# A change to a kernel

A Trainium2 kernel in raw Bass. Each change is traced through the code before it is run; then its result is given, and at the end why.

## The inputs

The reference program's inputs, by name, type and shape:

~~~text
x: float32 [256, 512]
src: int32 [4096]
dst: int32 [4096]
edge_weight: float32 [4096]
L0_gnn_weight: float32 [512, 512]
L0_gnn_bias: float32 [512]
L1_gnn_ln_gamma: float32 [512]
L1_gnn_ln_beta: float32 [512]
L1_gnn_cheb_W: float32 [5, 512, 512]
L1_gnn_cheb_b: float32 [512]
L1_gnn_lin_W: float32 [512, 512]
L1_gnn_lin_b: float32 [512]
~~~

## The kernel

This version passes the check below. Parts that the changes do not touch are left out, as marked.

~~~python
from contextlib import ExitStack
import numpy as np
import concourse.bass as bass
import concourse.mybir as mybir
F32 = mybir.dt.float32
F32R = mybir.dt.float32r
BF16 = mybir.dt.bfloat16
I32 = mybir.dt.int32
ALU = mybir.AluOpType
ACT = mybir.ActivationFunctionType
P = 128
N = 256
NH = N // P
E = 4096
EC = E // P
D = 512
# ... lines 17 to 24 stand in the diff
RAW = 2
PIECE = 2
PC = DC // PIECE
def pieces_by(engine):
    pool = {(0, 0), (0, 1), (1, 0), (1, 1)}
    out = [(s, p) for s in range(NW) for p in range(PIECE)]
    return [x for x in out if (x in pool) == (engine == "pool")]
def low_count(s, engine):
    return sum(1 for x in pieces_by(engine) if x[0] <= s)
def build(nc, x, edges, edge_w, w0, wt, cols, rows, out):
    ctx = ExitStack()
    with ctx:
        def sb(name, shape, dt, where=ctx):
            return where.enter_context(nc.sbuf_tensor(name, shape, dt))
        def sem(name):
            return ctx.enter_context(nc.semaphore(name))
        x_sb = sb("x_sb", [P, NH, D], F32)
        x1 = sb("x1", [P, NH, D], F32)
        u = sb("u", [P, NH, D], F32)
        row_bias = sb("row_bias", [P, 3, D], F32)
        col_gb = sb("col_gb", [P, 2, DC], F32)
        t32 = sb("t32", [P, DC, N], F32)
        t_hi = sb("t_hi", [P, DC, N], F32R)
        t_lo = sb("t_lo", [P, DC, N], F32R)
        raw = sb("raw", [P, RAW, DC, D], F32)
        w_hi = [sb(f"w_hi{i}", [P, DC, D], F32R) for i in range(2)]
        w_lo = [sb(f"w_lo{i}", [P, DC, D], F32R) for i in range(2)]
        sup_hi = sb("sup_hi", [P, NH, D], F32R)
        sup_lo = sb("sup_lo", [P, NH, D], F32R)
        adj = sb("adj", [P, NH, N], F32R)
        iota_i = sb("iota_i", [P, N], I32)
        iota = sb("iota", [P, N], BF16)
        eye = sb("eye", [P, P + N], F32)
        ones = sb("ones", [P, P], F32)
        ones_r = sb("ones_r", [P, 2], F32R)
        half_neg = sb("half_neg", [P, NH], F32)
        ed_i = sb("ed_i", [P, 2, EC], I32)
        ed_f = sb("ed_f", [P, 2, EC], F32)
# ... lines 63 to 70 stand in the diff
        deg0 = sb("deg0", [P, NH], F32)
        dn = sb("dn", [P, NH], F32)
        sup_scale = sb("sup_scale", [P, NH], F32)
        degw = sb("degw", [P, NH], F32)
        deg_not = sb("deg_not", [P, NH], F32)
        deg_safe = sb("deg_safe", [P, NH], F32)
        dpow = sb("dpow", [P, NH], F32)
        dinv = sb("dinv", [P, NH], F32)
        dinv_m2 = sb("dinv_m2", [P, NH], F32)
# ... lines 80 to 86 stand in the diff
        a_lo = sb("a_lo", [P, NH, N], F32)
        aw = sb("aw", [P, NH, N], F32)
        diag = sb("diag", [P, NH, P], F32)
        p32 = sb("p32", [P, NH, N], F32)
        p_hi = sb("p_hi", [P, NH, N], F32R)
        p_lo = sb("p_lo", [P, NH, N], F32R)
        b32 = sb("b32", [P, K, NH, D], F32)
# ... lines 94 to 122 stand in the diff
        counted, adj_made, deg_done, deg_copied, dn_made, sscale_made = (sem(n) for n in (
            "counted", "adj_made", "deg_done", "deg_copied", "dn_made", "sscale_made"))
        sup_done, suphi_made, suplo_made, agg_done, x1_made, x1b_made = (sem(n) for n in (
            "sup_done", "suphi_made", "suplo_made", "agg_done", "x1_made", "x1b_made"))
        xn_made, xturned, t32_made, xhi_made, xlo_made = (sem(n) for n in (
            "xn_made", "xturned", "t32_made", "xhi_made", "xlo_made"))
        aw_done, alo_made, aw_made, guard1, guard2, dpow_made, dinv_made, dinv2_made = (sem(n) for n in (
            "aw_done", "alo_made", "aw_made", "guard1", "guard2", "dpow_made", "dinv_made", "dinv2_made"))
        diag_made, bc_done, p32_made, phi_made, plo_made = (sem(n) for n in (
            "diag_made", "bc_done", "p32_made", "phi_made", "plo_made"))
        z_done = sem("z_done")
        y_done = sem("y_done")
        b32_made, bhi_made, blo_made = sem("b32_made"), sem("bhi_made"), sem("blo_made")
        b2c_made, lin_done, xl_made, g_made, leaky_made, res_made = (sem(n) for n in (
            "b2c_made", "lin_done", "xl_made", "g_made", "leaky_made", "res_made"))
# ... lines 138 to 144 stand in the diff
                    sp.wait_ge(whi_made, PIECE * (s - RAW + 1))
                    if low_count(s - RAW, "pool"):
                        sp.wait_ge(wlo_pool, low_count(s - RAW, "pool"))
                    if low_count(s - RAW, "dve"):
                        sp.wait_ge(wlo_dve, low_count(s - RAW, "dve"))
                sp.dma_start(raw[:, s % RAW], src.rearrange("(c p) f -> p c f", p=P)).then_inc(in_w[s % RAW], 16)
                if s == 0:
                    sp.dma_start(row_bias[:], rows).then_inc(in_rows, 16)
                    sp.dma_start(col_gb[:], cols).then_inc(in_cols, 16)
            for h in range(NH):
                sp.wait_ge(res_made, h + 1)
                sp.dma_start(out[h * P:(h + 1) * P, :], res[:, h]).then_inc(out_done, 16)
            sp.wait_ge(out_done, 16 * NH)
        @block.gpsimd
        def _(pool):
            nc.gpsimd.iota(iota_i[:], pattern=[[1, N]], base=0, channel_multiplier=0).then_inc(iota_made, 1)
            nc.gpsimd.memset(eye[:], 0.0).then_inc(eye_clear, 1)
            nc.gpsimd.memset(half_neg[:], -0.5).then_inc(half_made, 1)
            pool.wait_ge(eye_clear, 1)
            nc.gpsimd.affine_select(out=eye[:], in_=eye[:], compare_op=ALU.not_equal, fill=1.0, base=P,
                                    pattern=[[-1, P + N]], channel_multiplier=1).then_inc(eye_made, 1)
            nc.gpsimd.memset(ones[:], 1.0).then_inc(ones_made, 1)
            def low(n):
                s, p = pieces_by("pool")[n]
                part = slice(p * PC, (p + 1) * PC)
                slot = W_SLOT[s]
                pool.wait_ge(whi_made, PIECE * s + p + 1)
                if s == 2:
                    pool.wait_ge(sup_done, NH)
                nc.gpsimd.tensor_tensor(w_lo[slot][:, part], raw[:, s % RAW, part],
                                        w_hi[slot][:, part].bitcast(F32), ALU.subtract).then_inc(wlo_pool, 1)
            pool.wait_ge(half_made, 1)
            pool.wait_ge(ve_made, 1)
            nc.gpsimd.tensor_tensor(rs[:, 0], ve[:, 0], half_neg[:], ALU.pow).then_inc(rs_made, 1)
            low(0)
            low(1)
            pool.wait_ge(in_rows, 16)
            pool.wait_ge(u_made, NH)
            for h in range(NH):
                nc.gpsimd.tensor_tensor(x_sb[:, h], x_sb[:, h], row_bias[:, 0], ALU.add).then_inc(xb_made, 1)
            pool.wait_ge(deg_copied, 1)
# ... lines 186 to 188 left out
            nc.gpsimd.tensor_tensor(sup_scale[:], dn[:], rs[:, 0], ALU.mult).then_inc(sscale_made, 1)
            low(2)
            low(3)
            for h in range(NH):
                pool.wait_ge(ve_made, 2 + h)
                nc.gpsimd.tensor_tensor(rs[:, 1, h:h + 1], ve[:, 1, h:h + 1], half_neg[:, 0:1],
                                        ALU.pow).then_inc(rs_made, 1)
            for h in range(NH):
                pool.wait_ge(u1_made, h + 1)
                nc.gpsimd.tensor_tensor(x1[:, h], x1[:, h], row_bias[:, 2], ALU.add).then_inc(x1b_made, 1)
            pool.wait_ge(guard2, 1)
            nc.gpsimd.tensor_tensor(dpow[:], deg_safe[:], half_neg[:], ALU.pow).then_inc(dpow_made, 1)
            for h in range(NH):
                pool.wait_ge(b32_made, 2 * NH + h + 1)
                nc.gpsimd.tensor_tensor(b32[:, 0, h], b32[:, 2, h], row_bias[:, 1],
# ... lines 204 to 211 stand in the diff
                if s == 2:
                    act.wait_ge(sup_done, NH)
                elif slot >= 2:
                    act.wait_ge(aw_done, NH)
                elif s == 4:
                    act.wait_ge(y_done, NH)
                elif s == 6:
                    act.wait_ge(z_done, 1)
                for p in range(PIECE):
                    part = slice(p * PC, (p + 1) * PC)
                    nc.scalar.activation(w_hi[slot][:, part], raw[:, s % RAW, part], ACT.Copy).then_inc(whi_made, 1)
            def src_group(g):
# ... lines 224 to 263 stand in the diff
            high(6)
        @block.vector
        def _(dve):
            nc.vector.memset(ones_r[:].bitcast(F32), 1.0).then_inc(onesr_made, 1)
            dve.wait_ge(iota_made, 1)
            nc.vector.tensor_copy(iota[:], iota_i[:]).then_inc(iota_cast, 1)
            dve.wait_ge(in_edges, 16)
            nc.vector.tensor_copy(ed_f[:], ed_i[:]).then_inc(edges_cast, 1)
            dve.wait_ge(in_ew, 16)
            nc.vector.tensor_copy(ew_hi[:], ew[:]).then_inc(ew_hi_made, 1)
            dve.wait_ge(ew_hi_made, 1)
            nc.vector.tensor_tensor(ew_lo[:], ew[:], ew_hi[:].bitcast(F32), ALU.subtract).then_inc(ew_ready, 1)
            dve.wait_ge(edges_cast, 1)
            dve.wait_ge(iota_cast, 1)
            def onehot_loop(first, last):
                with dve.Fori(first // GRP, last // GRP) as g:
                    for j in range(GRP):
                        for side in (0, 1):
                            made = nc.vector.tensor_scalar(onehot[:, g * GRP + j, side], iota[:],
# ... lines 283 to 297 stand in the diff
                slot = W_SLOT[s]
# ... lines 299 to 339 stand in the diff
                dve.wait_ge(xb_made, h + 1)
# ... lines 341 to 367 stand in the diff
                    dve.wait_ge(sup_done, NH)
                nc.vector.tensor_copy(t_hi[:, c:c + 2], t32[:, c:c + 2]).then_inc(xhi_made, 1)
# ... lines 370 to 402 stand in the diff
                    for h in range(NH):
                        dve.wait_ge(y_done, NH * i + h + 1)
                        nc.vector.tensor_tensor(b32[:, k, h], z_ps[k][h][:], b32[:, k + 2, h],
                                                ALU.subtract).then_inc(b32_made, 1)
                scale = 0.5 if k == 1 else 1.0
                for h in range(NH):
                    dve.wait_ge(b32_made, NH * i + h + 1)
                    nc.vector.tensor_scalar(hi[:, h], b32[:, k, h], scale, None, ALU.mult).then_inc(bhi_made, 1)
                for h in range(NH):
                    dve.wait_ge(bhi_made, NH * i + h + 1)
# ... lines 413 to 424 stand in the diff
            low(8)
            low(9)
            b_split(3, 1)
            xl = b32[:, 4]
            for h in range(NH):
                dve.wait_ge(lin_done, h + 1)
                dve.wait_ge(x1b_made, h + 1)
                nc.vector.tensor_tensor(xl[:, h], lin_ps[h][:], x1[:, h], ALU.add).then_inc(xl_made, 1)
            for h in range(NH):
                dve.wait_ge(y_done, NH * 4 + h + 1)
                dve.wait_ge(b2c_made, h + 1)
# ... lines 436 to 446 stand in the diff
                for q in range(NH):
                    mm = nc.tensor.matmul(count_ps[q][:, 0:N], onehot[:, c, 1, q * P:(q + 1) * P],
                                          onehot[:, c, 0], start=first, stop=last)
                return mm
            def count_group(g, first=False, last=False):
                for j in range(GRP):
                    pe.wait_ge(onehots, g * GRP + j + 1)
# ... lines 454 to 461 stand in the diff
                for c in range(DC):
# ... lines 463 to 471 stand in the diff
                if low_count(s, "dve"):
                    pe.wait_ge(wlo_dve, low_count(s, "dve"))
            def times_weight(ps, s, h, terms, first, last):
                slot = W_SLOT[s]
                for n, (a, w) in enumerate(terms):
                    for c in range(DC):
                        mm = nc.tensor.matmul(ps[h][:], (t_hi, t_lo)[a][:, c, h * P:(h + 1) * P],
                                              (w_hi, w_lo)[w][slot][:, c],
                                              start=first and n == 0 and c == 0,
                                              stop=last and n == len(terms) - 1 and c == DC - 1)
                return mm
            pe.wait_ge(thi_made, 2)
# ... lines 484 to 489 stand in the diff
                for q in range(NH):
# ... lines 491 to 502 stand in the diff
                        pe.wait_ge(made, q + 1)
# ... lines 504 to 529 stand in the diff
                for c in range(DC):
                    mm = nc.tensor.transpose(t_ps[c // 2][:, (c % 2) * N + h * P:(c % 2) * N + (h + 1) * P],
                                             u[:, h, c * P:(c + 1) * P], eye[:, P:2 * P])
                mm.then_inc(xturned, 1)
            def z_term(s, ps, closes):
                pe.wait_ge(whi_made, PIECE * (s + 1))
                for h in range(NH):
                    times_weight(ps, s, h, [(0, 0), (1, 0)], True, False)
                low_wait(s)
                for h in range(NH):
                    mm = times_weight(ps, s, h, [(0, 1)], False, closes is not None)
                    if closes is not None:
                        mm.then_inc(closes, 1)
                    elif h == NH - 1:
                        mm.then_inc(z_done, 1)
            def propagate(i, k):
                hi, lo = b_hi[(i - 1) % 2], b_lo[(i - 1) % 2]
                for h in range(NH):
                    for n, (pt, bt, made) in enumerate(((p_hi, hi, bhi_made), (p_lo, hi, bhi_made),
                                                        (p_hi, lo, blo_made))):
                        for m in range(NH):
                            pe.wait_ge(made, NH * (i - 1) + m + 1)
                            mm = nc.tensor.matmul(z_ps[k][h][:], pt[:, m, h * P:(h + 1) * P], bt[:, m],
                                                  start=False, stop=n == 2 and m == NH - 1)
                    mm.then_inc(y_done, 1)
# ... lines 555 to 573 stand in the diff
           L1_gnn_cheb_W, L1_gnn_cheb_b, L1_gnn_lin_W, L1_gnn_lin_b):
    import concourse.bacc as bacc
    from concourse.bass_utils import run_bass_kernel_spmd
    a = {k: np.asarray(v) for k, v in locals().items() if k not in ("bacc", "run_bass_kernel_spmd")}
    cheb = a["L1_gnn_cheb_W"]
    arrays = {
        "x": a["x"],
        "edges": np.stack([a["src"].reshape(P, EC), a["dst"].reshape(P, EC)], axis=1),
        "edge_w": a["edge_weight"].reshape(P, EC),
        "w0": a["L0_gnn_weight"],
        "wt": np.stack([cheb[k].T for k in range(K - 1, -1, -1)] + [a["L1_gnn_lin_W"].T]),
        "cols": np.stack([a[n].reshape(DC, P).T for n in ("L1_gnn_ln_gamma", "L1_gnn_ln_beta")], axis=1),
        "rows": np.broadcast_to(np.stack([a["L0_gnn_bias"], a["L1_gnn_cheb_b"], a["L1_gnn_lin_b"]]), (P, 3, D)),
    }
    arrays = {n: np.ascontiguousarray(v) for n, v in arrays.items()}
# ... lines 589 to 591 left out
    aps.append(nc.dram_tensor("out", (N, D), F32, kind="ExternalOutput").ap())
    build(nc, *aps)
    return run_bass_kernel_spmd(nc, [arrays], core_ids=[0]).results[0]["out"]
~~~

## The check

Each version is built for the chip and then run in the instruction-level simulator with its race detector on. The run must end, and the outputs must be finite and agree with the reference within bounds. A version can fail by a data race, a semaphore race, a deadlock, NaN or inf, wrong values, a read of memory that it has not written, or a refusal by the build. The simulator fills memory that was never written with NaN and refuses most reads of bytes that still belong to an earlier tile.

## Change 1, to the kernel above

~~~diff
--- before.py
+++ after.py
@@ -17,8 +17,8 @@
 DC = D // P
 K = 5
 EPS = 1e-5
-GRP = 4
-SR = 2 * GRP
+GRP = 8
+NG = EC // GRP
 NW = 1 + K + 1
 LIN = NW - 1
 W_SLOT = [0, 1, 0, 2, 1, 3, 0]
@@ -63,8 +63,12 @@
         ew = sb("ew", [P, EC], F32)
         ew_hi = sb("ew_hi", [P, EC], F32R)
         ew_lo = sb("ew_lo", [P, EC], F32)
-        stats = sb("stats", [P, 3, NH, 6], F32)
-        mv = sb("mv", [P, 3, NH, 2], F32)
+        x_sum = sb("x_sum", [P, NH], F32)
+        x_nmean = sb("x_nmean", [P, NH], F32)
+        x_sq = sb("x_sq", [P, NH], F32)
+        scratch = sb("scratch", [P, D], F32)
+        stats = sb("stats", [P, 2, NH, 6], F32)
+        mv = sb("mv", [P, 2, NH, 2], F32)
         ve = sb("ve", [P, 2, NH], F32)
         rs = sb("rs", [P, 2, NH], F32)
         eps1 = sb("eps1", [P, NH], F32)
@@ -80,7 +84,7 @@
         edge_mem = ExitStack()
         onehot = sb("onehot", [P, EC, 2, N], BF16, edge_mem)
         wdst = sb("wdst", [P, EC, 2, N], F32R, edge_mem)
-        src_r = sb("src_r", [P, SR, N], F32R, edge_mem)
+        src_r = sb("src_r", [P, 2, GRP, N], F32R, edge_mem)
         edge_mem.close()
         w_hi += [sb(f"w_hi{i}", [P, DC, D], F32R) for i in (2, 3)]
         w_lo += [sb(f"w_lo{i}", [P, DC, D], F32R) for i in (2, 3)]
@@ -94,29 +98,31 @@
         b_hi = [sb(f"b_hi{i}", [P, NH, D], F32R) for i in range(2)]
         b_lo = [sb(f"b_lo{i}", [P, NH, D], F32R) for i in range(2)]
         act_out = sb("act_out", [P, NH, D], F32)
+        leaky = sb("leaky", [P, NH, D], F32)
         res = sb("res", [P, NH, D], F32)
         bank = [ctx.enter_context(nc.psum_tensor(f"bank{i}", [P, D], F32)) for i in range(8)]
         pair_a, pair_b, pair_c, pair_d = (bank[2 * i:2 * i + 2] for i in range(4))
         count_ps, agg_ps = pair_a, pair_a
         t_ps = pair_b
-        sup_ps, aw_ps = pair_c, pair_c
-        deg_ps, bc_ps = pair_d[0], pair_d[1]
+        sup_ps, aw_ps = pair_c, pair_d
+        deg_ps, bc_ps = pair_a[0], pair_c[0]
         z_ps = {4: pair_a, 3: pair_b, 2: pair_d, 1: pair_c, 0: pair_a}
         lin_ps = pair_b
-        in_edges, in_ew, in_x, in_cols, in_rows = (sem(n) for n in (
-            "in_edges", "in_ew", "in_x", "in_cols", "in_rows"))
+        in_edges, in_ew, in_cols, in_rows = (sem(n) for n in ("in_edges", "in_ew", "in_cols", "in_rows"))
+        in_x = [sem(f"in_x{i}") for i in range(NH)]
         in_w = [sem(f"in_w{i}") for i in range(RAW)]
         out_done = sem("out_done")
         iota_made, iota_cast, eye_clear, eye_made, ones_made, onesr_made, half_made = (sem(n) for n in (
             "iota_made", "iota_cast", "eye_clear", "eye_made", "ones_made", "onesr_made", "half_made"))
         edges_cast, ew_hi_made, ew_ready = sem("edges_cast"), sem("ew_hi_made"), sem("ew_ready")
         onehots = sem("onehots")
-        wdsts = sem("wdsts")
+        wdst_hi, wdst_lo = sem("wdst_hi"), sem("wdst_lo")
         srcs = sem("srcs")
         srcs_used = sem("srcs_used")
         stats_made, mv_made, u_made, ve_made, rs_made, eps1_made = (sem(n) for n in (
             "stats_made", "mv_made", "u_made", "ve_made", "rs_made", "eps1_made"))
         xb_made = sem("xb_made")
+        sum_made, mean_made, sq_made = sem("sum_made"), sem("mean_made"), sem("sq_made")
         u1_made = sem("u1_made")
         whi_made, wlo_dve, wlo_pool = sem("whi_made"), sem("wlo_dve"), sem("wlo_pool")
         turned, thi_made, tlo_made = sem("turned"), sem("thi_made"), sem("tlo_made")
@@ -138,7 +144,10 @@
         block = ctx.enter_context(nc.Block())
         @block.sync
         def _(sp):
-            sp.dma_start(x_sb[:], x.rearrange("(h p) d -> p h d", p=P)).then_inc(in_x, 16)
+            sp.dma_start(ed_i[:], edges).then_inc(in_edges, 16)
+            for h in range(NH):
+                sp.dma_start(x_sb[:, h], x[h * P:(h + 1) * P, :]).then_inc(in_x[h], 16)
+            sp.dma_start(ew[:], edge_w).then_inc(in_ew, 16)
             for s in range(NW):
                 src = w0 if s == 0 else wt[s - 1]
                 if s >= RAW:
@@ -204,8 +213,6 @@
                                         ALU.subtract).then_inc(b2c_made, 1)
         @block.scalar
         def _(act):
-            act.dma_start(ed_i[:], edges).then_inc(in_edges, 16)
-            act.dma_start(ew[:], edge_w).then_inc(in_ew, 16)
             def high(s):
                 slot = W_SLOT[s]
                 act.wait_ge(in_w[s % RAW], 16 * (s // RAW + 1))
@@ -224,40 +231,60 @@
                 act.wait_ge(onehots, GRP * (g + 1))
                 if g >= 2:
                     act.wait_ge(srcs_used, g - 1)
-                nc.scalar.activation(src_r[:, (g % 2) * GRP:(g % 2 + 1) * GRP],
-                                     onehot[:, g * GRP:(g + 1) * GRP, 0], ACT.Copy).then_inc(srcs, 1)
+                nc.scalar.activation(src_r[:, g % 2], onehot[:, g * GRP:(g + 1) * GRP, 0], ACT.Copy).then_inc(srcs, 1)
+            def wdst_high(g):
+                for c in range(g * GRP, (g + 1) * GRP):
+                    act.wait_ge(onehots, c + 1)
+                    nc.scalar.activation(wdst[:, c, 0], onehot[:, c, 1], ACT.Copy,
+                                         scale=ew_hi[:, c:c + 1].bitcast(F32)).then_inc(wdst_hi, 1)
+            for h in range(NH):
+                act.wait_ge(in_x[h], 16)
+                nc.scalar.activation(scratch[:], x_sb[:, h], ACT.Copy, accum_out=x_sum[:, h:h + 1]).then_inc(sum_made, 1)
+                act.wait_ge(sum_made, h + 1)
+            for h in range(NH):
+                act.wait_ge(mean_made, h + 1)
+                nc.scalar.activation(u[:, h], x_sb[:, h], ACT.Relu, bias=x_nmean[:, h:h + 1]).then_inc(u_made, 1)
             high(0)
+            for h in range(NH):
+                nc.scalar.activation(scratch[:], x_sb[:, h], ACT.Square, bias=x_nmean[:, h:h + 1],
+                                     accum_out=x_sq[:, h:h + 1]).then_inc(sq_made, 1)
+                act.wait_ge(sq_made, h + 1)
+            act.wait_ge(ew_hi_made, 1)
             for i in range(2):
                 act.wait_ge(turned, NH)
                 nc.scalar.activation(t_hi[:, 2 * i:2 * i + 2], t_ps[i][:].rearrange("p (c n) -> p c n", c=2),
                                      ACT.Copy).then_inc(thi_made, 1)
+            wdst_high(0)
             src_group(0)
-            src_group(1)
+            wdst_high(1)
             for h in range(NH):
                 act.wait_ge(sscale_made, 1)
                 act.wait_ge(sup_done, h + 1)
                 nc.scalar.activation(sup_hi[:, h], sup_ps[h][:], ACT.Copy,
                                      scale=sup_scale[:, h:h + 1]).then_inc(suphi_made, 1)
+            src_group(1)
+            wdst_high(2)
             high(1)
-            for g in range(2, EC // GRP):
-                src_group(g)
+            src_group(2)
+            wdst_high(3)
+            src_group(3)
             act.wait_ge(in_cols, 16)
             act.wait_ge(xturned, NH)
             for c in range(DC):
                 nc.scalar.activation(t32[:, c], t_ps[c // 2][:, (c % 2) * N:(c % 2 + 1) * N], ACT.Identity,
                                      scale=col_gb[:, 0, c:c + 1], bias=col_gb[:, 1, c:c + 1]).then_inc(t32_made, 1)
-            for h in range(NH):
-                act.wait_ge(aw_done, h + 1)
-                nc.scalar.activation(a_lo[:, h], aw_ps[h][:, N:2 * N], ACT.Copy).then_inc(alo_made, 1)
-            high(2)
-            act.wait_ge(p32_made, NH)
-            nc.scalar.activation(p_hi[:], p32[:], ACT.Copy).then_inc(phi_made, 1)
-            high(3)
             def b_copy(i, k):
                 for h in range(NH):
                     act.wait_ge(y_done, NH * i + h + 1)
                     nc.scalar.activation(b32[:, k, h], z_ps[k][h][:], ACT.Copy).then_inc(b32_made, 1)
+            high(2)
             b_copy(0, 4)
+            for h in range(NH):
+                act.wait_ge(aw_done, h + 1)
+                nc.scalar.activation(a_lo[:, h], aw_ps[h][:, N:2 * N], ACT.Copy).then_inc(alo_made, 1)
+            high(3)
+            act.wait_ge(p32_made, NH)
+            nc.scalar.activation(p_hi[:], p32[:], ACT.Copy).then_inc(phi_made, 1)
             high(4)
             b_copy(1, 3)
             high(5)
@@ -283,15 +310,13 @@
                                                            ed_f[:, side, bass.ds(g * GRP + j, 1)], None,
                                                            ALU.is_equal)
                         made.then_inc(onehots, 1)
-            def wdst_loop(first, last):
-                with dve.Fori(first // GRP, last // GRP) as g:
-                    for j in range(GRP):
-                        for part, scale in ((0, ew_hi[:].bitcast(F32)), (1, ew_lo[:])):
-                            made = nc.vector.tensor_scalar(wdst[:, g * GRP + j, part], iota[:],
-                                                           ed_f[:, 1, bass.ds(g * GRP + j, 1)],
-                                                           scale[:, bass.ds(g * GRP + j, 1)],
-                                                           ALU.is_equal, ALU.mult)
-                        made.then_inc(wdsts, 1)
+            def wdst_low(g):
+                chunks = slice(g * GRP, (g + 1) * GRP)
+                dve.wait_ge(ew_ready, 1)
+                dve.wait_ge(onehots, (g + 1) * GRP)
+                nc.vector.tensor_tensor(wdst[:, chunks, 1], onehot[:, chunks, 1],
+                                        ew_lo[:, chunks].unsqueeze(2).broadcast_to([P, GRP, N]),
+                                        ALU.mult).then_inc(wdst_lo, 1)
             def low(n):
                 s, p = pieces_by("dve")[n]
                 part = slice(p * PC, (p + 1) * PC)
@@ -299,41 +324,34 @@
                 dve.wait_ge(whi_made, PIECE * s + p + 1)
                 nc.vector.tensor_tensor(w_lo[slot][:, part], raw[:, s % RAW, part],
                                         w_hi[slot][:, part].bitcast(F32), ALU.subtract).then_inc(wlo_dve, 1)
-            onehot_loop(0, EC // 2)
-            dve.wait_ge(in_x, 16)
-            for h in range(NH):
-                nc.vector.bn_stats(stats[:, 0, h], x_sb[:, h]).then_inc(stats_made, 1)
-            for h in range(NH):
-                dve.wait_ge(stats_made, h + 1)
-                nc.vector.bn_aggr(mv[:, 0, h], stats[:, 0, h]).then_inc(mv_made, 1)
-            for h in range(NH):
-                dve.wait_ge(mv_made, h + 1)
-                nc.vector.tensor_scalar(u[:, h], x_sb[:, h], mv[:, 0, h, 0:1], 0.0,
-                                        ALU.subtract, ALU.max).then_inc(u_made, 1)
-            nc.vector.tensor_scalar(ve[:, 0], mv[:, 0, :, 1], EPS, None, ALU.add).then_inc(ve_made, 1)
-            onehot_loop(EC // 2, EC)
+            for h in range(NH):
+                dve.wait_ge(sum_made, h + 1)
+                nc.vector.tensor_scalar(x_nmean[:, h:h + 1], x_sum[:, h:h + 1], -1.0 / D, None,
+                                        ALU.mult).then_inc(mean_made, 1)
+            onehot_loop(0, 3 * GRP)
             for i in range(2):
                 dve.wait_ge(thi_made, i + 1)
                 nc.vector.tensor_tensor(t_lo[:, 2 * i:2 * i + 2], t_ps[i][:].rearrange("p (c n) -> p c n", c=2),
                                         t_hi[:, 2 * i:2 * i + 2].bitcast(F32), ALU.subtract).then_inc(tlo_made, 1)
+            dve.wait_ge(sq_made, NH)
+            nc.vector.tensor_scalar(ve[:, 0], x_sq[:], 1.0 / D, EPS, ALU.mult, ALU.add).then_inc(ve_made, 1)
+            onehot_loop(3 * GRP, EC)
             dve.wait_ge(eye_made, 1)
             for q in range(NH):
                 dve.wait_ge(counted, 1)
                 nc.vector.scalar_tensor_tensor(out=adj[:, q], in0=count_ps[q][:, 0:N], scalar=1.0,
                                                in1=eye[:, P - q * P:P - q * P + N], op0=ALU.min,
                                                op1=ALU.add).then_inc(adj_made, 1)
-            dve.wait_ge(ew_ready, 1)
-            wdst_loop(0, 4)
             dve.wait_ge(deg_done, 1)
             nc.vector.tensor_copy(deg0[:], deg_ps[:, 0:2 * NH].rearrange("p (h t) -> p h t", t=2)[:, :, 0])\
                 .then_inc(deg_copied, 1)
-            wdst_loop(4, 12)
+            wdst_low(0)
             for h in range(NH):
                 dve.wait_ge(suphi_made, h + 1)
                 nc.vector.scalar_tensor_tensor(out=sup_lo[:, h], in0=sup_ps[h][:], scalar=sup_scale[:, h:h + 1],
                                                in1=sup_hi[:, h].bitcast(F32), op0=ALU.mult,
                                                op1=ALU.subtract).then_inc(suplo_made, 1)
-            wdst_loop(12, 16)
+            wdst_low(1)
             for h in range(NH):
                 dve.wait_ge(agg_done, h + 1)
                 dve.wait_ge(dn_made, 1)
@@ -341,27 +359,26 @@
                 nc.vector.scalar_tensor_tensor(out=x1[:, h], in0=agg_ps[h][:], scalar=dn[:, h:h + 1],
                                                in1=x_sb[:, h], op0=ALU.mult, op1=ALU.add).then_inc(x1_made, 1)
                 dve.wait_ge(x1_made, h + 1)
-                nc.vector.bn_stats(stats[:, 1, h], x1[:, h]).then_inc(stats_made, 1)
-                dve.wait_ge(stats_made, NH + 2 * h + 1)
-                nc.vector.bn_aggr(mv[:, 1, h], stats[:, 1, h]).then_inc(mv_made, 1)
-                dve.wait_ge(mv_made, NH + 2 * h + 1)
-                nc.vector.tensor_scalar(u[:, h], x1[:, h], mv[:, 1, h, 0:1], 0.0,
+                nc.vector.bn_stats(stats[:, 0, h], x1[:, h]).then_inc(stats_made, 1)
+                dve.wait_ge(stats_made, 2 * h + 1)
+                nc.vector.bn_aggr(mv[:, 0, h], stats[:, 0, h]).then_inc(mv_made, 1)
+                dve.wait_ge(mv_made, 2 * h + 1)
+                nc.vector.tensor_scalar(u[:, h], x1[:, h], mv[:, 0, h, 0:1], 0.0,
                                         ALU.subtract, ALU.max).then_inc(u1_made, 1)
-                nc.vector.tensor_scalar(eps1[:, h:h + 1], mv[:, 1, h, 1:2], EPS, EPS,
+                nc.vector.tensor_scalar(eps1[:, h:h + 1], mv[:, 0, h, 1:2], EPS, EPS,
                                         ALU.add, ALU.mult).then_inc(eps1_made, 1)
                 dve.wait_ge(u1_made, h + 1)
-                nc.vector.bn_stats(stats[:, 2, h], u[:, h]).then_inc(stats_made, 1)
-                dve.wait_ge(stats_made, NH + 2 * h + 2)
-                nc.vector.bn_aggr(mv[:, 2, h], stats[:, 2, h]).then_inc(mv_made, 1)
-                dve.wait_ge(mv_made, NH + 2 * h + 2)
+                nc.vector.bn_stats(stats[:, 1, h], u[:, h]).then_inc(stats_made, 1)
+                dve.wait_ge(stats_made, 2 * h + 2)
+                nc.vector.bn_aggr(mv[:, 1, h], stats[:, 1, h]).then_inc(mv_made, 1)
+                dve.wait_ge(mv_made, 2 * h + 2)
                 dve.wait_ge(eps1_made, h + 1)
-                nc.vector.tensor_scalar(ve[:, 1, h:h + 1], mv[:, 2, h, 1:2], eps1[:, h:h + 1], None,
+                nc.vector.tensor_scalar(ve[:, 1, h:h + 1], mv[:, 1, h, 1:2], eps1[:, h:h + 1], None,
                                         ALU.add).then_inc(ve_made, 1)
             for h in range(NH):
                 dve.wait_ge(rs_made, 2 + h)
-                nc.vector.tensor_scalar(u[:, h], u[:, h], mv[:, 2, h, 0:1], rs[:, 1, h:h + 1],
+                nc.vector.tensor_scalar(u[:, h], u[:, h], mv[:, 1, h, 0:1], rs[:, 1, h:h + 1],
                                         ALU.subtract, ALU.mult).then_inc(xn_made, 1)
-            wdst_loop(16, EC)
             for c in range(0, DC, 2):
                 dve.wait_ge(t32_made, c + 2)
                 if c == 0:
@@ -370,33 +387,6 @@
                 dve.wait_ge(xhi_made, c // 2 + 1)
                 nc.vector.tensor_tensor(t_lo[:, c:c + 2], t32[:, c:c + 2], t_hi[:, c:c + 2].bitcast(F32),
                                         ALU.subtract).then_inc(xlo_made, 1)
-            for h in range(NH):
-                dve.wait_ge(alo_made, h + 1)
-                nc.vector.scalar_tensor_tensor(out=aw[:, h], in0=aw_ps[h][:, 0:N], scalar=1.0, in1=a_lo[:, h],
-                                               op0=ALU.mult, op1=ALU.add,
-                                               accum_out=degw[:, h:h + 1]).then_inc(aw_made, 1)
-            dve.wait_ge(aw_made, NH)
-            nc.vector.tensor_scalar(deg_not[:], degw[:], 0.0, None, ALU.is_le).then_inc(guard1, 1)
-            dve.wait_ge(guard1, 1)
-            nc.vector.scalar_tensor_tensor(out=deg_safe[:], in0=degw[:], scalar=0.0, in1=deg_not[:],
-                                           op0=ALU.max, op1=ALU.add).then_inc(guard2, 1)
-            dve.wait_ge(dpow_made, 1)
-            nc.vector.scalar_tensor_tensor(out=dinv[:], in0=degw[:], scalar=0.0, in1=dpow[:],
-                                           op0=ALU.is_gt, op1=ALU.mult).then_inc(dinv_made, 1)
-            dve.wait_ge(dinv_made, 1)
-            nc.vector.tensor_scalar(dinv_m2[:], dinv[:], -2.0, None, ALU.mult).then_inc(dinv2_made, 1)
-            for h in range(NH):
-                nc.vector.tensor_scalar(diag[:, h], eye[:, P:2 * P], dinv[:, h:h + 1], None,
-                                        ALU.mult).then_inc(diag_made, 1)
-            low(0)
-            low(1)
-            dve.wait_ge(dinv2_made, 1)
-            dve.wait_ge(bc_done, 1)
-            for h in range(NH):
-                nc.vector.scalar_tensor_tensor(out=p32[:, h], in0=aw[:, h], scalar=dinv_m2[:, h:h + 1],
-                                               in1=bc_ps[:, 0:N], op0=ALU.mult, op1=ALU.mult).then_inc(p32_made, 1)
-            dve.wait_ge(phi_made, 1)
-            nc.vector.tensor_tensor(p_lo[:], p32[:], p_hi[:].bitcast(F32), ALU.subtract).then_inc(plo_made, 1)
             def b_split(i, k):
                 hi, lo = b_hi[i % 2], b_lo[i % 2]
                 if k < 3:
@@ -413,12 +403,41 @@
                     nc.vector.scalar_tensor_tensor(out=lo[:, h], in0=b32[:, k, h], scalar=scale,
                                                    in1=hi[:, h].bitcast(F32), op0=ALU.mult,
                                                    op1=ALU.subtract).then_inc(blo_made, 1)
+            wdst_low(2)
+            wdst_low(3)
+            low(0)
+            low(1)
+            for h in range(NH):
+                dve.wait_ge(alo_made, h + 1)
+                nc.vector.scalar_tensor_tensor(out=aw[:, h], in0=aw_ps[h][:, 0:N], scalar=1.0, in1=a_lo[:, h],
+                                               op0=ALU.mult, op1=ALU.add,
+                                               accum_out=degw[:, h:h + 1]).then_inc(aw_made, 1)
+            dve.wait_ge(aw_made, NH)
+            nc.vector.tensor_scalar(deg_not[:], degw[:], 0.0, None, ALU.is_le).then_inc(guard1, 1)
+            dve.wait_ge(guard1, 1)
+            nc.vector.scalar_tensor_tensor(out=deg_safe[:], in0=degw[:], scalar=0.0, in1=deg_not[:],
+                                           op0=ALU.max, op1=ALU.add).then_inc(guard2, 1)
+            dve.wait_ge(dpow_made, 1)
+            nc.vector.scalar_tensor_tensor(out=dinv[:], in0=degw[:], scalar=0.0, in1=dpow[:],
+                                           op0=ALU.is_gt, op1=ALU.mult).then_inc(dinv_made, 1)
+            dve.wait_ge(dinv_made, 1)
+            nc.vector.tensor_scalar(dinv_m2[:], dinv[:], -2.0, None, ALU.mult).then_inc(dinv2_made, 1)
+            for h in range(NH):
+                nc.vector.tensor_scalar(diag[:, h], eye[:, P:2 * P], dinv[:, h:h + 1], None,
+                                        ALU.mult).then_inc(diag_made, 1)
             b_split(0, 4)
             low(2)
             low(3)
-            b_split(1, 3)
+            dve.wait_ge(dinv2_made, 1)
+            dve.wait_ge(bc_done, 1)
+            for h in range(NH):
+                nc.vector.scalar_tensor_tensor(out=p32[:, h], in0=aw[:, h], scalar=dinv_m2[:, h:h + 1],
+                                               in1=bc_ps[:, 0:N], op0=ALU.mult, op1=ALU.mult).then_inc(p32_made, 1)
+            dve.wait_ge(phi_made, 1)
+            nc.vector.tensor_tensor(p_lo[:], p32[:], p_hi[:].bitcast(F32), ALU.subtract).then_inc(plo_made, 1)
             low(4)
             low(5)
+            b_split(1, 3)
             low(6)
             low(7)
             b_split(2, 2)
@@ -436,11 +455,11 @@
                 nc.vector.tensor_tensor(act_out[:, h], z_ps[0][h][:], b32[:, 0, h],
                                         ALU.subtract).then_inc(g_made, 1)
                 dve.wait_ge(g_made, h + 1)
-                nc.vector.scalar_tensor_tensor(out=act_out[:, h], in0=act_out[:, h], scalar=0.01,
+                nc.vector.scalar_tensor_tensor(out=leaky[:, h], in0=act_out[:, h], scalar=0.01,
                                                in1=act_out[:, h], op0=ALU.mult, op1=ALU.max).then_inc(leaky_made, 1)
                 dve.wait_ge(leaky_made, h + 1)
                 dve.wait_ge(xl_made, h + 1)
-                nc.vector.tensor_tensor(res[:, h], act_out[:, h], xl[:, h], ALU.add).then_inc(res_made, 1)
+                nc.vector.tensor_tensor(res[:, h], leaky[:, h], xl[:, h], ALU.add).then_inc(res_made, 1)
         @block.tensor
         def _(pe):
             def count_chunk(c, first, last):
@@ -454,8 +473,6 @@
                     mm = count_chunk(g * GRP + j, first and j == 0, last and j == GRP - 1)
                 return mm
             count_group(0, first=True)
-            with pe.Fori(1, EC // GRP // 2) as g:
-                count_group(g)
             pe.wait_ge(eye_made, 1)
             for h in range(NH):
                 pe.wait_ge(u_made, h + 1)
@@ -463,9 +480,8 @@
                     mm = nc.tensor.transpose(t_ps[c // 2][:, (c % 2) * N + h * P:(c % 2) * N + (h + 1) * P],
                                              u[:, h, c * P:(c + 1) * P], eye[:, P:2 * P])
                 mm.then_inc(turned, 1)
-            with pe.Fori(EC // GRP // 2, EC // GRP - 1) as g:
+            with pe.Fori(1, NG - 1) as g:
                 count_group(g)
-            count_group(EC // GRP - 1, last=True).then_inc(counted, 1)
             def low_wait(s):
                 if low_count(s, "pool"):
                     pe.wait_ge(wlo_pool, low_count(s, "pool"))
@@ -484,6 +500,13 @@
             pe.wait_ge(whi_made, PIECE)
             for h in range(NH):
                 times_weight(sup_ps, 0, h, [(0, 0)], True, False)
+            pe.wait_ge(tlo_made, 2)
+            for h in range(NH):
+                times_weight(sup_ps, 0, h, [(1, 0)], False, False)
+            count_group(NG - 1, last=True).then_inc(counted, 1)
+            low_wait(0)
+            for h in range(NH):
+                times_weight(sup_ps, 0, h, [(0, 1)], False, True).then_inc(sup_done, 1)
             pe.wait_ge(adj_made, NH)
             pe.wait_ge(onesr_made, 1)
             for h in range(NH):
@@ -491,12 +514,22 @@
                     mm = nc.tensor.matmul(deg_ps[:, 2 * h:2 * h + 2], adj[:, q, h * P:(h + 1) * P], ones_r[:],
                                           start=q == 0, stop=q == NH - 1)
             mm.then_inc(deg_done, 1)
-            pe.wait_ge(tlo_made, 2)
-            for h in range(NH):
-                times_weight(sup_ps, 0, h, [(1, 0)], False, False)
-            low_wait(0)
-            for h in range(NH):
-                times_weight(sup_ps, 0, h, [(0, 1)], False, True).then_inc(sup_done, 1)
+            def weighted(g):
+                pe.wait_ge(srcs, g + 1)
+                pe.wait_ge(wdst_lo, g + 1)
+                for j in range(GRP):
+                    c = g * GRP + j
+                    pe.wait_ge(wdst_hi, c + 1)
+                    for m in range(NH):
+                        mm = nc.tensor.matmul(aw_ps[m][:], src_r[:, g % 2, j, m * P:(m + 1) * P],
+                                              wdst[:, c].rearrange("p t n -> p (t n)"),
+                                              start=c == 0, stop=c == EC - 1)
+                        if c == EC - 1:
+                            mm.then_inc(aw_done, 1)
+                if c < EC - 1:
+                    mm.then_inc(srcs_used, 1)
+            weighted(0)
+            pe.wait_ge(deg_copied, 1)
             for h in range(NH):
                 for part, made, tile in ((0, suphi_made, sup_hi), (1, suplo_made, sup_lo)):
                     for q in range(NH):
@@ -504,26 +537,7 @@
                         mm = nc.tensor.matmul(agg_ps[h][:], adj[:, q, h * P:(h + 1) * P], tile[:, q],
                                               start=part == 0 and q == 0, stop=part == 1 and q == NH - 1)
                 mm.then_inc(agg_done, 1)
-            def weighted(g, first=False, last=False):
-                for r in range(2):
-                    pe.wait_ge(srcs, 2 * g + r + 1)
-                    for j in range(GRP):
-                        c = g * SR + r * GRP + j
-                        pe.wait_ge(wdsts, c + 1)
-                        for m in range(NH):
-                            mm = nc.tensor.matmul(aw_ps[m][:], src_r[:, r * GRP + j, m * P:(m + 1) * P],
-                                                  wdst[:, c].rearrange("p t n -> p (t n)"),
-                                                  start=first and r == 0 and j == 0,
-                                                  stop=last and r == 1 and j == GRP - 1)
-                            if r == 1 and j == GRP - 1 and last:
-                                mm.then_inc(aw_done, 1)
-                    if not (last and r == 1):
-                        mm.then_inc(srcs_used, 1)
-            pe.wait_ge(suplo_made, NH)
-            weighted(0, first=True)
-            with pe.Fori(1, EC // SR - 1) as g:
-                weighted(g)
-            weighted(EC // SR - 1, last=True)
+            weighted(1)
             for h in range(NH):
                 pe.wait_ge(xn_made, h + 1)
                 pe.wait_ge(tlo_made, 2)
@@ -555,19 +569,20 @@
             pe.wait_ge(xlo_made, 2)
             pe.wait_ge(x1_made, NH)
             z_term(1, z_ps[4], y_done)
+            weighted(2)
+            weighted(3)
+            z_term(2, z_ps[3], None)
             pe.wait_ge(ones_made, 1)
             pe.wait_ge(diag_made, NH)
-            pe.wait_ge(deg_copied, 1)
             nc.tensor.matmul(bc_ps[:, 0:N], ones[:], diag[:].rearrange("p h n -> p (h n)"), start=True,
                              stop=True).then_inc(bc_done, 1)
-            z_term(2, z_ps[3], None)
+            z_term(3, z_ps[2], None)
             pe.wait_ge(plo_made, 1)
             propagate(1, 3)
-            z_term(3, z_ps[2], None)
+            z_term(4, z_ps[1], None)
             propagate(2, 2)
-            z_term(4, z_ps[1], None)
+            z_term(5, z_ps[0], None)
             propagate(3, 1)
-            z_term(5, z_ps[0], None)
             z_term(6, lin_ps, lin_done)
             propagate(4, 0)
 def kernel(x, src, dst, edge_weight, L0_gnn_weight, L0_gnn_bias, L1_gnn_ln_gamma, L1_gnn_ln_beta,
~~~

### Trace

1. Hunks in order.
 - Constants: `GRP` 4 to 8, `SR` gone, `NG = EC // GRP` = 32/8 = 4.
 - New `x_sum`, `x_nmean`, `x_sq`, `scratch`; `stats` and `mv` go from 3 to 2 sets; `src_r` becomes `[P, 2, GRP, N]`.
 - New `leaky`; `aw_ps` moves to pair_d (banks 6, 7), `deg_ps` to bank 0, `bc_ps` to bank 4.
 - Semaphores: `in_x` per half, `wdst_hi`/`wdst_lo`, `sum_made`, `mean_made`, `sq_made`.
 - SP now issues the edge loads and the x halves; ScalarE computes means, relu, squares and the wdst high parts; VectorE computes wdst low parts, with reordered blocks; PE is reordered.

2. Onehots and counting. `onehot_loop(0, 3 * GRP)` runs `Fori(0, 3)` with 8 chunks each, so `onehots` reaches 24; the second call runs `Fori(3, 4)` and reaches 32. On PE, `count_group(0)`, `Fori(1, NG - 1)` (g = 1, 2), then group 3 closes. All chunks 0..31 are covered. PE's group 3 comes after sup terms (0,0) and (1,0), while VectorE makes t_lo before its last group; no reverse dependency.

3. x statistics. ScalarE waits `in_x[h]`, writes `scratch` and `x_sum`, then waits `sum_made`, h+1. The wait orders the two scratch writes. VectorE computes `x_nmean` = -sum/512, `mean_made` 1, 2. ScalarE `Relu` with bias x_nmean gives max(x-mean, 0), matching the old subtract/max. Bias is `[128,1]` pointer, legal. Square with bias and accum gives the sum of squares; /D + EPS gives the old variance + EPS. `high(0)` stands between; the earlier scratch write was already waited for. Is the accumulator output cleared per instruction? x_sum of h=1 would be wrong otherwise; the Trainium skill describes accum as adding along the free dim and does not detail the reset. The ordinary accumulate-per-instruction reading applies.

4. Does x_sb change under the Squares? GpSimd's x_sb += row_bias waits `pool.wait_ge(u_made, NH)`, which covers the Relu reads but not the Squares. Formerly the stats read preceded u_made through mv. Now Square reads x_sb after u_made. GpSimd order: before that line come `pool.wait_ge(ve_made, 1)` and the `rs` pow. `ve_made` 1 is incremented by VectorE after `dve.wait_ge(sq_made, NH)`, so both Squares finished reading before x_sb is rewritten. Closed by `pool.wait_ge(ve_made, 1)`. Is there a cycle? GpSimd `low(0)`, `low(1)` come after ve_made; PE's `low_wait(0)` needs wlo_pool 2; sq needs ScalarE past `high(0)`, and before that `mean_made` from VectorE and SP's loads. VectorE reaches sq after t_lo, which needs thi_made, from ScalarE after its Squares, `ew_hi_made` and `turned`. No cycle.

5. VectorE startup: `in_edges`, `in_ew`, then ew_hi, wait, ew_lo; `ew_hi_made` is then available to ScalarE. In SP the ew DMA is unconditional. `sum_made` is awaited next. Fine. `ew_hi` is read by ScalarE as scale through a bitcast F32 `[P,1]` slice; ScalarE waits `ew_hi_made`.

6. wdst. High: ScalarE `Copy` with a pointer scale from onehot[:, c, 1] (bf16) into F32R; scale 1 × ew_hi is exact. Passing code already uses Copy with `scale=sup_scale[:, h:h + 1]`, a pointer of the same form. Low: tensor_tensor of bf16 onehot `[P, 8, N]` and fp32 broadcast `[P, GRP, N]` to F32R; `onehot[:, chunks, 1]` is `[P,8,256]`, matching. Inputs all start at partition 0. `ew_ready` is waited. Counts: wdst_high(g) gives 8(g+1); PE waits c+1. wdst_low gives g+1.

7. Memory overlap of the edge region. `edge_mem.close()` frees onehot, wdst and src_r; later tensors (w_hi 2, 3, w_lo 2, 3, a_lo, aw, diag, p32, p_hi, b32 and so on) reuse these addresses. Sizes per partition: onehot 32·2·256·2 = 32768; wdst 32·2·256·4 = 65536; src_r 2·8·256·4 = 16384 (before: 8·256·4 = 8192). Overlay order: w_hi2, w_hi3, w_lo2, w_lo3 at 4·512·4 = 8192 each cover offsets 0..32768, exactly onehot. Then a_lo 2048 bytes (32768..34816), aw 2048, diag 1024, p32 2048, p_hi 2048, p_lo 2048 (ending 44032), then b32 5·2·512·4 = 20480 (44032..64512), b_hi 2×4096 (..72704), b_lo 2×4096 (..80896), act_out 4096 (..84992), leaky 4096 (..89088), res 4096 (..93184). wdst occupies 32768..98304, src_r 98304..114688. wdst chunk c takes 2048 bytes at 32768+2048c. The order assumes contiguous stack allocation, and any tensor in lines left out could shift it; the unchanged diff gap at lines 87-99 shows only these names.

8. Now the early writers into this region. ScalarE runs `high(2)`, then `b_copy(0, 4)`, before the aw_done wait. `b_copy(0, 4)` writes `b32[:, 4, h]`: offset 44032 + 4·4096 = 60416 to 64512. In wdst that is (60416−32768)/2048 = chunk 13.5 to 15.5, so chunks 13, 14, 15. These belong to group 1 (chunks 8..15). PE reads them in `weighted(1)`, before the `xn_made` transposes and z_term(1); `b_copy` waits `y_done`, incremented at the end of z_term(1). Matmuls complete in program order, so weighted(1) has read them. ScalarE's own writes of chunks 13..15 precede, PE having waited for them. Closed by `act.wait_ge(y_done, NH * i + h + 1)`.

9. Other region writers. `high(2)`: W_SLOT[2] = 0, outside the region. `high(3)`: slot 2, `elif slot >= 2: act.wait_ge(aw_done, NH)`. a_lo is written after aw_done h+1: at h=0, PE's aw_done 1 comes from `aw_ps[0]` matmul of c = 31; the m=1 matmul of c=31 may still run, reading chunk 31 (96256..98304) and src_r. a_lo at 32768.. is chunk 0, finished. aw at 34816.. is chunk 1. Fine. `degw` etc. lie outside. VectorE `low`: dve pieces are all except slabs 0 and 1 pool pieces, so low(0), low(1) are s=2, slot 0. Low(2), low(3) are s=3, slot 2 after whi of high(3) behind aw_done. GpSimd `low(2)`, `low(3)` are s=1, slot 1, not in the region. diag, p32 follow aw_made. b_split(0,4) writes b_hi[0] at 64512..68608 and b_lo[0] at 72704..: wdst chunks 15..17 and 19.5..; VectorE reaches b_split(0, 4) after alo_made, behind aw_done. Closed.

10. PSUM. Bank 0: count_ps[0], then deg_ps, then agg_ps[0], then z_ps[4][0]. deg matmuls wait `adj_made, NH`, so counts are read. deg in bank 0 with `start=q == 0` for h=0, then h=1 in other columns: sequential groups, safe. agg waits `deg_copied`. z_term(1) into pair_a waits `x1_made, NH`, so agg is read. Bank 0's zero region: t_ps is pair_b, untouched. Interleaving: transposes in pair_b during count groups; sup_ps in pair_c during the count: separate banks.

11. aw_ps (pair_d) opens in weighted(0) and stays open until weighted(3); between come agg in pair_a, transposes and z_term(1) in pair_a. z_term(2) writes pair_b: t_ps there was read by ScalarE t32, and z_term(1) waited `xlo_made` 2. z_term(3) in pair_d needs aw_ps read: ScalarE a_lo and VectorE aw. PE waits `diag_made, NH` before, which follows `aw_made, NH`, which follows alo_made. Closed. bc_ps in bank 4 (pair_c): sup_ps was last read by sup_lo, and agg waited suplo_made. z_term(4) to pair_c[0] overwrites bc_ps: PE waited `plo_made, 1` after p32. z_term(5) to pair_a waits? z_ps[4] is read by b_copy(0,4): propagate(1,3) waits bhi_made. Closed. lin_ps pair_b holds z_ps[3]: propagate(2,2) waits on bhi_made 4, after b32_made from b_copy(1,3). Closed.

12. `weighted` structure: `if c < EC - 1: mm.then_inc(srcs_used, 1)`; group 0 gives 1, group 1 gives 2. src_group(2) waits srcs_used 1, src_group(3) waits 2. Both fall before ScalarE's xturned wait; weighted(1) precedes xn transposes on PE. src_group(1) needs no wait.

13. Deadlock walk. PE weighted(0) needs srcs 1, wdst_lo 1, wdst_hi 8; wdst_low(0) sits after deg_copied on VectorE, deg precedes weighted(0) on PE. wdst_high(0..1) precede ScalarE's sscale wait. onehots 16 suffices there. sup_done needs PE low_wait(0) and count group 3. wdst_high(3) needs onehots 32, fine. agg needs suplo, VectorE after wdst_low(0); weighted(1) needs wdst_low(1), placed before agg reads. weighted(2), (3) need wdst_low(2), (3), after xlo. Next on VectorE, low(0) needs whi of s=2: `high(2)` needs in_w[0] and sup_done. SP's load s=2 needs whi_made 2 and wlo_pool 2. Good. low(0) does overwrite w_lo[0] after sup_done via whi. ScalarE b_copy(0,4) needs z_term(1): wlo_pool 4, GpSimd low(2), (3) after whi of `high(1)`. GpSimd dn needs deg_copied. OK. z_term(2) needs wlo_dve 2. aw needs weighted(3).
 high(3) waits load s=3, which needs s=1's lows: done. b_split(0,4) needs b32_made 2: done. low(2) needs high(3): aw_done, no VectorE. bc needs diag_made; PE z_term(2) earlier. p32 waits bc_done: PE has it after z_term(2). p_hi on ScalarE after high(3). z_term(3) needs wlo_dve 4, given before p32. plo. z_term(4) needs wlo_dve 6 and `high(4)`.

14. `high(4)`: slot W_SLOT[4]=1; waits `y_done, NH` (z_term(1) done with slot 1). Load s=4 into raw[0] needs whi 6 and wlo_dve 2. VectorE low(4), low(5) before b_split(1,3). propagate(1,3) precedes z_term(4) on PE; b_copy(1,3) follows high(4). z_term(5) uses slot 3: high(5) after b_copy(1,3), waits aw_done only; slot 3 is fresh. low(6), (7) after b_split(1,3), load s=5 needs wlo_dve 4. propagate(2,2) needs blo 4, ok. z_term(5) needs low(7) before b_split(2,2); propagate(3,1) needs b_split(2,2). high(6): slot 0, `act.wait_ge(z_done, 1)`.

15. `z_done` check. z_term(2) is the first with closes None, so z_done 1 still means slot 0 of s=2 is free, since it precedes z_term(3) in PE's order. w_lo[0] is read by it too, before the increment. s=6 low(8), (9): load s=6 into raw[0] needs low(5). VectorE low(8), (9) come after b_split(2,2), which waits y_done 6 from propagate(2,2): no PE dependency on low(8) until z_term(6). Closed.

16. Y sequence: b32_made counts. b_copy(0,4) gives 2, b_copy(1,3) 4, b_split(2,2) 6: order held, since b_split(2) follows b_split(1) waiting b32_made 4. z_term(5) into z_ps[0]= pair_a before propagate(3,1), with groups in separate banks: fine. y_done ordering is PE order.

17. Semaphore and race details. `x_nmean` `mean_made` single engine. stats_made: h=0 gives 1, 2; h=1 gives 3, 4; waits 2h+1, 2h+2 fit. `u` rewritten by VectorE `u1`: prior readers are PE transposes, finished before thi. ScalarE wrote u. `x1` reading x_sb waits xb_made. `t_hi` rewrite waits sup_done. t_ps in xn transposes was read by t_lo, PE `tlo_made, 2`. ones_r for deg is waited. `leaky` at 84992..89088, written after aw_done.

18. Space: growth is scratch 2048 bytes; leaky lies inside the overlay, src_r's +8192 sets the region's end to 114688. Rough total outside: x_sb, x1, u 12288; row_bias 6144; t tiles 12288; raw 16384; w 0/1 tiles 32768; sup 8192; adj 2048; onward about 6000: near 96 KB. With 114688 the sum is about 210,900 bytes against about 208 KiB, so bytes are due. Main: 12288+6144+32+12288+16384+32768+8192+2048 = 90144. iota_i 1024, iota 512, eye 1536, ones 512, ones_r 8, half_neg 8, ed_i 256, ed_f 256, ew three 384: 4496, total 94640. scratch 2048, x smalls 24, stats 96, mv 32, ve/rs 32, about ten `[P,NH]` tiles 80: 96952. Plus 114688 = 211640. Slack is about 1,200 bytes; padding of some fifteen small tiles to 32 bytes adds about 24 each, near 450. It fits, if the limit is the skill's approximate 208 KiB.

19. Forecast: every access traced closes; the riskiest is Square reading x_sb late, closed by `pool.wait_ge(ve_made, 1)`. The remaining doubt is space, with about 1 KB of slack. The version is expected to pass.

Verdict before the run: it passes the check (chance of passing: 77 in 100).

### Result

The version passed the check.

## Why change 1 passed

A near version deadlocked:

~~~text
DeadlockException: Deadlock detected!
simulate(): machine quiescent with 14 timeline(s) still parked — deadlock:
  Core 0: PE waits for DVE, DVE waits for ACT, ACT waits for PE.
  The program has branches, so an instruction said to be still to come may never run.
  Core 0: PE is stuck at I-1094 (EventSemaphore, just before kernel.py:532): wdst_lo (Sem121) is 3 and must be >= 4. DVE I-610 (TensorTensor, kernel.py:320) would add 1, but comes 6 instructions after I-600, where DVE is stuck.
  Core 0: DVE is stuck at I-600 (EventSemaphore, just before ker
~~~

From that version to this one (the hunks that bear on the fault; 3 others are left out):

~~~diff
--- before.py
+++ after.py
@@ -105,6 +105,6 @@
         count_ps, agg_ps = pair_a, pair_a
         t_ps = pair_b
-        sup_ps, aw_ps = pair_c, pair_c
-        deg_ps, bc_ps = pair_d[0], pair_d[1]
+        sup_ps, aw_ps = pair_c, pair_d
+        deg_ps, bc_ps = pair_a[0], pair_c[0]
         z_ps = {4: pair_a, 3: pair_b, 2: pair_d, 1: pair_c, 0: pair_a}
         lin_ps = pair_b
@@ -379,5 +376,4 @@
                 nc.vector.tensor_scalar(ve[:, 1, h:h + 1], mv[:, 1, h, 1:2], eps1[:, h:h + 1], None,
                                         ALU.add).then_inc(ve_made, 1)
-            wdst_low(2)
             for h in range(NH):
                 dve.wait_ge(rs_made, 2 + h)
@@ -392,32 +388,4 @@
                 nc.vector.tensor_tensor(t_lo[:, c:c + 2], t32[:, c:c + 2], t_hi[:, c:c + 2].bitcast(F32),
                                         ALU.subtract).then_inc(xlo_made, 1)
-            wdst_low(3)
-            for h in range(NH):
-                dve.wait_ge(alo_made, h + 1)
-                nc.vector.scalar_tensor_tensor(out=aw[:, h], in0=aw_ps[h][:, 0:N], scalar=1.0, in1=a_lo[:, h],
-                                               op0=ALU.mult, op1=ALU.add,
-                                               accum_out=degw[:, h:h + 1]).then_inc(aw_made, 1)
-            dve.wait_ge(aw_made, NH)
-            nc.vector.tensor_scalar(deg_not[:], degw[:], 0.0, None, ALU.is_le).then_inc(guard1, 1)
-            dve.wait_ge(guard1, 1)
-            nc.vector.scalar_tensor_tensor(out=deg_safe[:], in0=degw[:], scalar=0.0, in1=deg_not[:],
-                                           op0=ALU.max, op1=ALU.add).then_inc(guard2, 1)
-            dve.wait_ge(dpow_made, 1)
-            nc.vector.scalar_tensor_tensor(out=dinv[:], in0=degw[:], scalar=0.0, in1=dpow[:],
-                                           op0=ALU.is_gt, op1=ALU.mult).then_inc(dinv_made, 1)
-            dve.wait_ge(dinv_made, 1)
-            nc.vector.tensor_scalar(dinv_m2[:], dinv[:], -2.0, None, ALU.mult).then_inc(dinv2_made, 1)
-            for h in range(NH):
-                nc.vector.tensor_scalar(diag[:, h], eye[:, P:2 * P], dinv[:, h:h + 1], None,
-                                        ALU.mult).then_inc(diag_made, 1)
-            low(0)
-            low(1)
-            dve.wait_ge(dinv2_made, 1)
-            dve.wait_ge(bc_done, 1)
-            for h in range(NH):
-                nc.vector.scalar_tensor_tensor(out=p32[:, h], in0=aw[:, h], scalar=dinv_m2[:, h:h + 1],
-                                               in1=bc_ps[:, 0:N], op0=ALU.mult, op1=ALU.mult).then_inc(p32_made, 1)
-            dve.wait_ge(phi_made, 1)
-            nc.vector.tensor_tensor(p_lo[:], p32[:], p_hi[:].bitcast(F32), ALU.subtract).then_inc(plo_made, 1)
             def b_split(i, k):
                 hi, lo = b_hi[i % 2], b_lo[i % 2]
@@ -436,10 +404,39 @@
                                                    in1=hi[:, h].bitcast(F32), op0=ALU.mult,
                                                    op1=ALU.subtract).then_inc(blo_made, 1)
+            wdst_low(2)
+            wdst_low(3)
+            low(0)
+            low(1)
+            for h in range(NH):
+                dve.wait_ge(alo_made, h + 1)
+                nc.vector.scalar_tensor_tensor(out=aw[:, h], in0=aw_ps[h][:, 0:N], scalar=1.0, in1=a_lo[:, h],
+                                               op0=ALU.mult, op1=ALU.add,
+                                               accum_out=degw[:, h:h + 1]).then_inc(aw_made, 1)
+            dve.wait_ge(aw_made, NH)
+            nc.vector.tensor_scalar(deg_not[:], degw[:], 0.0, None, ALU.is_le).then_inc(guard1, 1)
+            dve.wait_ge(guard1, 1)
+            nc.vector.scalar_tensor_tensor(out=deg_safe[:], in0=degw[:], scalar=0.0, in1=deg_not[:],
+                                           op0=ALU.max, op1=ALU.add).then_inc(guard2, 1)
+            dve.wait_ge(dpow_made, 1)
+            nc.vector.scalar_tensor_tensor(out=dinv[:], in0=degw[:], scalar=0.0, in1=dpow[:],
+                                           op0=ALU.is_gt, op1=ALU.mult).then_inc(dinv_made, 1)
+            dve.wait_ge(dinv_made, 1)
+            nc.vector.tensor_scalar(dinv_m2[:], dinv[:], -2.0, None, ALU.mult).then_inc(dinv2_made, 1)
+            for h in range(NH):
+                nc.vector.tensor_scalar(diag[:, h], eye[:, P:2 * P], dinv[:, h:h + 1], None,
+                                        ALU.mult).then_inc(diag_made, 1)
             b_split(0, 4)
             low(2)
             low(3)
-            b_split(1, 3)
+            dve.wait_ge(dinv2_made, 1)
+            dve.wait_ge(bc_done, 1)
+            for h in range(NH):
+                nc.vector.scalar_tensor_tensor(out=p32[:, h], in0=aw[:, h], scalar=dinv_m2[:, h:h + 1],
+                                               in1=bc_ps[:, 0:N], op0=ALU.mult, op1=ALU.mult).then_inc(p32_made, 1)
+            dve.wait_ge(phi_made, 1)
+            nc.vector.tensor_tensor(p_lo[:], p32[:], p_hi[:].bitcast(F32), ALU.subtract).then_inc(plo_made, 1)
             low(4)
             low(5)
+            b_split(1, 3)
             low(6)
             low(7)
@@ -537,7 +529,14 @@
                 if c < EC - 1:
                     mm.then_inc(srcs_used, 1)
-            pe.wait_ge(suplo_made, NH)
-            for g in range(NG):
-                weighted(g)
+            weighted(0)
+            pe.wait_ge(deg_copied, 1)
+            for h in range(NH):
+                for part, made, tile in ((0, suphi_made, sup_hi), (1, suplo_made, sup_lo)):
+                    for q in range(NH):
+                        pe.wait_ge(made, q + 1)
+                        mm = nc.tensor.matmul(agg_ps[h][:], adj[:, q, h * P:(h + 1) * P], tile[:, q],
+                                              start=part == 0 and q == 0, stop=part == 1 and q == NH - 1)
+                mm.then_inc(agg_done, 1)
+            weighted(1)
             for h in range(NH):
                 pe.wait_ge(xn_made, h + 1)
@@ -571,17 +570,18 @@
             pe.wait_ge(x1_made, NH)
             z_term(1, z_ps[4], y_done)
+            weighted(2)
+            weighted(3)
+            z_term(2, z_ps[3], None)
             pe.wait_ge(ones_made, 1)
             pe.wait_ge(diag_made, NH)
-            pe.wait_ge(deg_copied, 1)
             nc.tensor.matmul(bc_ps[:, 0:N], ones[:], diag[:].rearrange("p h n -> p (h n)"), start=True,
                              stop=True).then_inc(bc_done, 1)
-            z_term(2, z_ps[3], None)
+            z_term(3, z_ps[2], None)
             pe.wait_ge(plo_made, 1)
             propagate(1, 3)
-            z_term(3, z_ps[2], None)
+            z_term(4, z_ps[1], None)
             propagate(2, 2)
-            z_term(4, z_ps[1], None)
+            z_term(5, z_ps[0], None)
             propagate(3, 1)
-            z_term(5, z_ps[0], None)
             z_term(6, lin_ps, lin_done)
             propagate(4, 0)
~~~

The easiest break is the order of the last weighted groups against the turn of `u`. Each engine runs its own stream in order, so a wait whose increment lies behind another engine's stuck wait never clears; that rule comes from the code and the message.

In the near version PE ran `for g in range(NG): weighted(g)` before the transposes that increment `xturned`. The message shows PE stuck there: `wdst_lo` is 3 and must be >= 4. The missing increment is `wdst_low(3)`, which VectorE issued only after the `t_lo` loop. VectorE is stuck at I-600, six instructions earlier, likely at `dve.wait_ge(t32_made, c + 2)`. `t32` is made by ScalarE after `act.wait_ge(xturned, NH)`, likely its stuck wait, and `xturned` comes from PE after `weighted(3)`.

Here PE issues only `weighted(0)` and `weighted(1)` before the transposes. `weighted(2)` and `weighted(3)` follow `z_term(1, z_ps[4], y_done)`, which stands after `pe.wait_ge(xlo_made, 2)`. VectorE's `wdst_low(0)` and `wdst_low(1)` come before its x1 work, and `wdst_low(2)` and `wdst_low(3)` after the `t_lo` loop, matching PE. `aw_ps` in `pair_d` keeps the open group clear of the work between.

The trace in hindsight. Step 13 decided it, with step 12's remark that `weighted(1)` precedes the xn transposes: `weighted(2), (3) need wdst_low(2), (3), after xlo`. It did not spell out the edge from `t32_made` through `xturned` back to PE, which is the one the near version closed into a cycle.

Two small slips changed nothing: step 1 says that ScalarE computes the means, where ScalarE makes the sums and VectorE makes `x_nmean` from them, and step 18's fifteen tiles at about 24 bytes each come to 360 bytes, not near 450. Step 3's reset of the accumulator per instruction was a guess, and step 7's contiguous allocation and step 18's padding rested on assumptions. The pass settles that the build accepts the space and that the simulator's sums agree; it does not settle the chip's accumulator reset, which was not run on a chip.

To carry over. When a change splits an accumulation into groups and moves them among engines' streams, follow each group's producer to its preceding waits, and check that none needs work the consumer issues after that group.
